# A change to a kernel

A Trainium2 kernel in raw Bass. Each change is traced through the code before it is run; then its result is given, and at the end why.

## The inputs

The reference program's inputs, by name, type and shape:

~~~text
x: float32 [8, 128, 512]
itok_B_3_7: int32 [8]
itok_Bx16_0_63: int32 [8, 16]
itok_B_207_1644: int32 [8]
L0_cond_A: float32 [8, 512, 16]
L0_cond_B: float32 [8, 16, 512]
L0_attn_weight_qkv: float32 [6144, 512]
L0_attn_weight_proj: float32 [512, 4096]
L0_cond2_Wq: float32 [4096, 512]
L0_cond2_Wk: float32 [1024, 512]
L0_cond2_Wv: float32 [1024, 512]
L0_cond2_Wo: float32 [512, 4096]
L0_cond2_q_norm_w: float32 [128]
L0_cond2_k_norm_w: float32 [128]
L0_cond2_k_cache: float32 [64, 32, 8, 128]
L0_cond2_v_cache: float32 [64, 32, 8, 128]
L0_ffn_W_base: float32 [512, 512]
L0_ffn_b_base: float32 [512]
L0_ffn_W_gate: float32 [8, 512]
L0_ffn_A: float32 [8, 16, 512]
L0_ffn_B: float32 [8, 512, 16]
~~~

## The kernel

This version passes the check below. Parts that the changes do not touch are left out, as marked.

~~~python
from contextlib import ExitStack
import numpy as np
import concourse.bass as bass
from concourse import mybir
F32 = mybir.dt.float32
F32R = mybir.dt.float32r
BF16 = mybir.dt.bfloat16
I32 = mybir.dt.int32
U32 = mybir.dt.uint32
ALU = mybir.AluOpType
ACT = mybir.ActivationFunctionType
AX = mybir.AxisListType
P = 128
N = 8
HID = 512
NC_ = HID // P
R = 16
G = 8
HG = 4
NH = G * HG
PAGE = 32
CACHED = 512
KC = CACHED // P
KEYS = CACHED + P
E = 8
# ... lines 26 to 29 left out
QW = HG * P
PW = QW + 2 * P
TILES_W = 10
# ... lines 33 to 35 left out
def block_program(nc, x, ids_adapter, table_pages, cache_len, lora_a, lora_b, w_qkv, w_proj, wq, wk, wv, wo,
# ... lines 37 to 40 left out
    with ctx:
        def at(name, shape, dt, kb):
            return nc.alloc_sbuf_tensor_at(name, shape, dt, offset=base0 + int(kb * KB))
        def sem(name):
            return ctx.enter_context(nc.semaphore(name))
# ... lines 46 to 48 left out
        xin = at("xin", [P, N, HID], F32, 40)
# ... lines 50 to 78 left out
        wo_hi = at("wo_hi", [P, 2, HG, HID], F32R, 48)
        wo_lo = at("wo_lo", [P, 2, HG, HID], F32R, 64)
# ... lines 81 to 85 left out
        qT_hi = at("qT_hi", [P, QW], F32R, 114)
        qT_lo = at("qT_lo", [P, QW], F32R, 116)
        rope_a = at("rope_a", [P, HG + 1, P], F32, 118)
        rope_b = at("rope_b", [P, HG + 1, P], F32, 120.5)
        kT_hi = at("kT_hi", [P, 2, KEYS], F32R, 123)
        kT_lo = at("kT_lo", [P, 2, KEYS], F32R, 128)
        wa_hi = at("wa_hi", [P, 2, NC_, PW], F32R, 136)
        wa_lo = at("wa_lo", [P, 2, NC_, PW], F32R, 160)
        wtile = at("wtile", [P, 2, HID], F32, 184)
        kraw = at("kraw", [P, 2, KC, P], F32, 188)
        vraw = at("vraw", [P, 2, KC, P], F32, 192)
        tab = at("tab", [P, 2, 4, P], F32, 196)
        mask = at("mask", [P, 2, KEYS], BF16, 200)
# ... lines 99 to 121 stand in the diff
        SM = 206.0
        blockmask = at("blockmask", [P, N], F32, SM)
# ... lines 124 to 143 left out
        ps_a = ctx.enter_context(nc.psum_tensor("ps_a", [P, 2 * HID], F32))
        ps_b = ctx.enter_context(nc.psum_tensor("ps_b", [P, 2 * HID], F32))
        ps_t = [ctx.enter_context(nc.psum_tensor(f"ps_t{i}", [P, HID], F32)) for i in range(2)]
        ps_q = ctx.enter_context(nc.psum_tensor("ps_q", [P, HID], F32))
        ps_o = ctx.enter_context(nc.psum_tensor("ps_o", [P, HID], F32))
# ... lines 149 to 156 left out
        x_in = [sem(f"x_in{i}") for i in range(2)]
# ... lines 158 to 173 left out
        tb = sem("tb")
        sin_ok = sem("sin_ok")
        tab_out = sem("tab_out")
        idx_ok = sem("idx_ok")
# ... lines 178 to 185 left out
        y_full = sem("y_full")
        y_done = sem("y_done")
        y_red = sem("y_red")
        fv_full = sem("fv_full")
# ... lines 190 to 196 left out
        zt_done = sem("zt_done")
        out2_full = sem("out2_full")
        out2_done = sem("out2_done")
        xres_in = [sem(f"xres_in{i}") for i in range(2)]
        x2_out = [sem(f"x2_out{i}") for i in range(2)]
        x2t_full = sem("x2t_full")
        x2t_hi = sem("x2t_hi")
        x2t_lo = sem("x2t_lo")
# ... lines 205 to 208 left out
        init3 = sem("init3")
        t_full = sem("t_full")
        t_hi = sem("t_hi")
        t_lo = sem("t_lo")
        s_full = sem("s_full")
        s_read = sem("s_read")
# ... lines 215 to 219 left out
        akv_full = sem("akv_full")
# ... lines 221 to 237 left out
        vc_lo = sem("vc_lo")
        pv_full = sem("pv_full")
        o_hi = sem("o_hi")
        o_lo = sem("o_lo")
        f_full = sem("f_full")
# ... lines 243 to 250 stand in the diff
        g_full = sem("g_full")
        gm = sem("gm")
# ... lines 253 to 255 left out
        ht_full = sem("ht_full")
# ... lines 257 to 261 left out
        x2b = sem("x2b")
        eb_ok = sem("eb_ok")
# ... lines 264 to 272 stand in the diff
        assert PER_G % 2 == 0
# ... lines 274 to 280 stand in the diff
        PAIRS = [(s, tp) for s in range(N) for tp in range(s // 2 + 1)]
        def y_bank(s, end):
            if end:
                return ps_a[:, (s % 2) * HID:(s % 2 + 1) * HID]
            return ps_o if s % 2 == 0 else ps_q
        def w_dst(wa, wo_t, wpar, t):
            one = bass.ds(wpar, 1)
            if t < 6:
                return wa[:, one, :, t * P:(t + 1) * P].rearrange("p a c m -> p (a c) m")
            return wo_t[:, one, :, (t - 6) * P:(t - 5) * P].rearrange("p a h m -> p (a h) m")
        def hi_lo_target(name, g, kpar1, lo):
# ... lines 292 to 298 left out
            if name[0] == "D":
                h = int(name[1])
                return pT[:, 0:KC, h * P:(h + 1) * P], HID
            return w_dst((wa_hi, wa_lo)[lo], (wo_hi, wo_lo)[lo], (g + 1) % 2, int(name[1:])), HID
        def wait_alone(eng, s, value):
            eng.wait_ge(s, value)
            eng.sem_inc(waits_alone, 1)
        block = ctx.enter_context(nc.Block())
# ... lines 307 to 321 stand in the diff
                sp.dma_start(bsel[R * n:R * n + R, :],
                             lora_b[bass.ds(a_id, 1), :, :].rearrange("a r i -> (a r) i")).then_inc(lora_in, 16)
# ... lines 324 to 341 left out
            def load_tables(n, par):
                sp.dma_start(tab[:, par, :, :].rearrange("p a d -> p (a d)"), tab_d[n]).then_inc(tab_in[par], 16)
                sp.dma_start(mask[:, par, 0:CACHED], mask_d[n]).then_inc(tab_in[par], 16)
            def load_wtile(g, t, slot):
                if t < HG:
                    src = wq[bass.ds(g * QW + t * P, P), :]
                elif t == HG:
                    src = wk[bass.ds(g * P, P), :]
                elif t == HG + 1:
                    src = wv[bass.ds(g * P, P), :]
# ... lines 352 to 359 stand in the diff
                        sp.dma_start(mask_d[n], maskall[:, n, :]).then_inc(tab_out, 16)
                sp.wait_ge(out2_done, s + 1)
                sp.dma_start(x2_d[s], x2sb[:, s % 2, :]).then_inc(x2_out[s % 2], 16)
                if s + 2 < N:
                    sp.dma_start(xres[:, s % 2, :], x[s + 2]).then_inc(xres_in[s % 2], 16)
                if s == 5:
# ... lines 366 to 376 stand in the diff
                if not last and n == 0:
                    wait_alone(sp, t_full, base)
                    load_wtile(g + 1, 0, 0)
                    load_wtile(g + 1, 1, 1)
                for name in groups_of(n, last):
                    if name[0] == "W" and int(name[1:]) + 2 < TILES_W:
                        t = int(name[1:])
                        wait_alone(sp, t_full, base + t_index(n, name, last)[0] + 1)
                        load_wtile(g + 1, t + 2, t % 2)
                if not (last and n >= N - 2):
                    wait_alone(sp, s_read, J * 4 + 4 + 2)
                    load_tables((n + 2) % N, n % 2)
            with sp.Fori(0, G - 1) as g:
                for n in range(N):
# ... lines 391 to 404 stand in the diff
                sp.dma_start(x2r[:, n, :], x2_d[n]).then_inc(x2r_in[n], 16)
            for n in range(N):
                sp.wait_ge(fin_done, n + 1)
                sp.dma_start(out[n], fin[:, n % 2, :]).then_inc(fin_out[n % 2], 16)
                if n + 2 < N:
                    sp.dma_start(x2r[:, n % 2, :], x2_d[n + 2]).then_inc(x2r_in[n % 2], 16)
# ... lines 411 to 413 left out
        def _(pool):
            pool.memset(ident[:], 0.0).then_inc(ident_ok, 1)
# ... lines 416 to 467 left out
            def step(g, n, last):
# ... lines 469 to 474 left out
                idx = idx_a if n < N - 2 else idx_b
# ... lines 476 to 484 left out
                if more:
                    wait_alone(pool, vc_lo, J + 1)
# ... lines 487 to 498 left out
            with pool.Fori(0, G - 1) as g:
                for n in range(N):
# ... lines 501 to 513 stand in the diff
        def mm3(pe, o, l_hi, l_lo, r_hi, r_lo, start, stop):
            pe.matmul(o, l_hi, r_lo, start=start, stop=False)
# ... lines 516 to 518 left out
        def _(pe):
            pe.wait_ge(ident_ok, 2)
            for n in range(N):
                pe.wait_ge(x_in[n // 4], 16)
                if n >= 2:
                    pe.wait_ge(xt_act if n % 2 == 0 else xt_dve, n // 2)
                for c in range(NC_):
                    mm = pe.transpose(ps_t[n % 2][:, c * P:(c + 1) * P], xin[:, n, c * P:(c + 1) * P], ident[:])
                mm.then_inc(xt_full, 1)
            pe.wait_ge(lora_in, 32 * N)
            for c in range(NC_):
                mm = pe.transpose(ps_q[:, c * P:(c + 1) * P], bsel[:, c * P:(c + 1) * P], ident[:])
# ... lines 531 to 534 left out
            for h in range(2):
                for c in range(NC_):
                    mm = pe.matmul(ps_a[:, h * HID:(h + 1) * HID], bselT[:, c, :],
# ... lines 538 to 549 left out
                def transposed(i, srcs):
                    pe.wait_ge(t2_done, t0 + i + 1)
                    for c, src in enumerate(srcs):
                        mm = pe.transpose(ps_t[i % 2][:, c * P:(c + 1) * P], src, ident[:])
                    return mm.then_inc(t2_full, 1)
# ... lines 555 to 615 left out
            def z_transposes(k):
                pe.wait_ge(z_done, k + 1)
                for half in range(2):
                    if k >= 1:
                        pe.wait_ge(zt_done, 2 * (k - 1) + half + 1)
                    for i in range(4):
                        g = 4 * half + i
                        mm = pe.transpose(ps_t[half][:, i * P:(i + 1) * P],
# ... lines 624 to 626 left out
            def z_products(k):
                s, tp = PAIRS[k]
                o = ps_o if s % 2 == 0 else ps_q
                if tp == 0 and s >= 2:
                    pe.wait_ge(out2_done, s - 1)
                for g in range(G):
                    if g % 4 == 0:
                        pe.wait_ge(zt_done, 2 * k + g // 4 + 1)
                    mm = pe.matmul(o[:, :], zT_ring[:, k % 2, g, :], fold_v[:, tp, g, :],
                                   start=(tp == 0 and g == 0), stop=(tp == s // 2 and g == G - 1))
                if tp == s // 2:
                    mm.then_inc(out2_full, 1)
            def x2_transposes(s):
                pe.wait_ge(out2_done, s + 1)
                if s >= 2:
                    pe.wait_ge(x2t_lo, s - 1)
                for c in range(NC_):
# ... lines 644 to 649 stand in the diff
                    z_transposes(k + 1)
                z_products(k)
# ... lines 652 to 658 stand in the diff
                for o, i in outs_ins:
                    mm = pe.transpose(ps_t[bank][:, o * P:(o + 1) * P], i, ident[:])
                return mm.then_inc(t_full, 1)
            def w_tile(idx, bank, t, arrivals):
                pe.wait_ge(wt_in[t % 2], arrivals)
                transposed(idx, bank, [(c, wtile[:, t % 2, c * P:(c + 1) * P]) for c in range(NC_)])
            def k_group(idx, bank, g, n):
                pe.wait_ge(kg_in[n % 2], (g * 4 + n // 2 + 1) * 64)
                transposed(idx, bank, [(c, kraw[:, n % 2, c, :]) for c in range(KC)])
            def project_q(n, wpar, cs):
                for c in cs:
                    wh, wl = (w[:, bass.ds(wpar, 1), c, 0:QW].rearrange("p a m -> p (a m)") for w in (wa_hi, wa_lo))
                    mm = mm3(pe, ps_q[:, :], x2T_hi[:, c, n, :], x2T_lo[:, c, n, :], wh, wl, c == 0, c == NC_ - 1)
                if cs[-1] == NC_ - 1:
                    mm.then_inc(aq_full, 1)
            def project_kv(n, wpar):
                for c in range(NC_):
                    wh, wl = (w[:, bass.ds(wpar, 1), c, QW:PW].rearrange("p a m -> p (a m)") for w in (wa_hi, wa_lo))
# ... lines 677 to 692 stand in the diff
            def values(cs, own_group, last_head_group):
                for c in cs:
                    if c == 0:
                        pe.wait_ge(t_lo, last_head_group + 1 + 2)
                    if c == KC:
                        pe.wait_ge(t_lo, own_group + 1 + 2)
                    mm = mm3(pe, ps_o[:, :], v_hi[:, c, :], v_lo[:, c, :], pT_hi[:, c, :], pT_lo[:, c, :],
                             c == 0, c == KC)
                if cs[-1] == KC:
                    mm.then_inc(pv_full, 1)
            def out_proj(wpar, heads):
                for h in heads:
                    wh, wl = (w[:, bass.ds(wpar, 1), h, :].rearrange("p a m -> p (a m)") for w in (wo_hi, wo_lo))
                    mm = mm3(pe, ps_o[:, :], oT_hi[:, h, :], oT_lo[:, h, :], wh, wl, h == 0, h == HG - 1)
# ... lines 707 to 712 stand in the diff
                par = n % 2
                names = groups_of(n, last)
                first = first and n == 0
                nxt = not (last and n == N - 1)
# ... lines 717 to 720 left out
                def idx(name):
                    i, bank = t_index(n, name, last)
                    return base + i, bank
                def scores(h):
                    pe.wait_ge(s_read, J * 4 + h + 1)
# ... lines 726 to 730 left out
                    mm3(pe, s[:, CACHED:KEYS], qT_hi[:, q], qT_lo[:, q], kT_hi[:, par, CACHED:KEYS],
                        kT_lo[:, par, CACHED:KEYS], True, True).then_inc(s_full, 1)
                def probs_group(h):
                    pe.wait_ge(p_dve if h < 2 else p_act, J * 2 + h % 2 + 1)
                    transposed(*idx(f"D{h}"), [(c, sm[:, h, c * P:(c + 1) * P]) for c in range(KC)])
                pe.wait_ge(t_lo, start + (2 if first else 0))
# ... lines 737 to 745 stand in the diff
                    values(range(KC + 1), start - 1, start - 2)
                if nxt:
                    k_group(*idx("K"), g + (n == N - 1), n1)
                    pe.wait_ge(rq_done, J + 1)
                    pe.wait_ge(sqq_done, (J + 1) * HG + 1)
                    if n == N - 1:
                        pe.wait_ge(t_lo, base + t_index(6, "W9", last)[0] + 1 + 2)
# ... lines 753 to 778 left out
                if nxt:
                    pe.wait_ge(s_read, J * 4 + 4 + 2)
                    own_k(J + 1)
                transposed(*idx("DS"), [(h, sm[:, h, CACHED:KEYS]) for h in range(HG)])
            for n in range(N):
                step(0, n, True, False)
            with pe.Fori(1, G - 1) as g:
                for n in range(N):
# ... lines 787 to 819 stand in the diff
                if n >= 2:
                    pe.wait_ge(fin_done, n - 1)
                    pe.wait_ge(hw_done, n - 1)
                for c in range(NC_):
# ... lines 824 to 831 stand in the diff
                    pe.wait_ge(ht_done, n)
                pe.transpose(ps_q[:, 0:P], hw[:, n % 2, :, :].rearrange("p e r -> p (e r)"), ident[:]
                             ).then_inc(ht_full, 1)
                pe.wait_ge(ht_done, n + 1)
# ... lines 836 to 847 stand in the diff
            for n in range(0, N, 2):
                act.wait_ge(xt_full, n + 1)
                act.activation(xT[:, :, n, :], ps_t[0][:, :].rearrange("p (c b) -> p c b", c=NC_), ACT.Copy
                               ).then_inc(xt_act, 1)
            act.wait_ge(xt_dve, N // 2)
            act.sem_inc(t2_done, 2)
            act.sem_inc(fv_even, 1)
# ... lines 855 to 861 left out
            def part_a(g, old=True):
                def copy_group(i):
                    act.wait_ge(t2_full, g * 10 + i + 1)
                    if i < 6:
                        dst, src = wT[:, i, :, :], ps_t[i % 2][:, :].rearrange("p (c b) -> p c b", c=NC_)
                    else:
                        dst, src = wpT[:, i - 6, :], ps_t[i % 2][:, :]
# ... lines 869 to 882 left out
            def soft_exp(i):
                s0, count = SOFT[i]
# ... lines 885 to 892 left out
            for h in range(HG):
                act.wait_ge(fv_full, (G - 1) * 4 + h + 1)
# ... lines 895 to 897 left out
            def x2_hi(s):
                act.wait_ge(x2t_full, s + 1)
                act.activation(x2T_hi[:, :, s, :],
                               ps_b[:, (s % 2) * HID:(s % 2 + 1) * HID].rearrange("p (c b) -> p c b", c=NC_),
                               ACT.Copy).then_inc(x2t_hi, 1)
            for k in range(len(PAIRS)):
# ... lines 904 to 906 left out
                    soft_exp(2)
# ... lines 908 to 919 stand in the diff
                if len(dst.shape) == 3:
                    src = src.rearrange("p (c m) -> p c m", c=dst.shape[1])
                act.activation(dst, src, ACT.Copy).then_inc(t_hi, 1)
            def copy_kv(J):
                act.wait_ge(akv_full, J + 1)
                act.activation(kvown[:, :, :].rearrange("p a d -> p (a d)"), ps_o[:, 0:2 * P], ACT.Copy
# ... lines 926 to 930 left out
            def own_k_hi(J, par):
                act.wait_ge(kt_full, J + 1)
                act.activation(kT_hi[:, par, CACHED:KEYS], ps_k, ACT.Copy).then_inc(kt_hi, 1)
            def squares_q(J, par, heads=range(HG)):
                for h in heads:
                    if h == 0:
                        act.wait_ge(ro_ab, (J + 1) * 3)
                    act.wait_ge(sqq_done, J * HG + h + 1)
# ... lines 939 to 955 stand in the diff
                base = g * PER_G + PRO
                names = groups_of(n, last)
                nxt = not (last and n == N - 1)
# ... lines 959 to 964 stand in the diff
                    act.wait_ge(s_read, J * 4 + h + 1 + 2)
                    act.activation(sm[:, h, :], sm[:, h, :], ACT.Exp, bias=mn[:, h:h + 1], scale=-1.0,
                                   accum_out=den[:, h:h + 1]).then_inc(e_done, 1)
                def own_v_hi():
                    act.wait_ge(kv_copied, J + 1)
                    act.wait_ge(pv_full, J + 1)
                    act.activation(v_hi[:, KC, :], kvown[:, 1, :], ACT.Copy).then_inc(vs_hi, 1)
# ... lines 972 to 978 stand in the diff
                exponentials(1)
                if len(w) > 1:
                    group(w[1])
                if not first:
                    output_hi(J)
# ... lines 984 to 1007 left out
            with act.Fori(1, G - 1) as g:
                for n in range(N):
# ... lines 1010 to 1036 stand in the diff
                act.activation(routes[:, n % 2, 0, :], ps_b[:, (n % 2) * HID + P:(n % 2) * HID + P + E], ACT.Exp,
                               bias=route1[:, n % 2, 0:1], accum_out=route1[:, n % 2, 1:2]).then_inc(ge, 1)
            def hw_copy(n):
# ... lines 1040 to 1047 stand in the diff
                    hw_copy(n - 1)
            hw_copy(N - 1)
        @block.vector
        def _(dve):
# ... lines 1052 to 1207 left out
            def tables():
                dve.wait_ge(sin_ok, 2)
                for which, w in ((0, qn_b), (2, kn_b)):
                    for half in range(2):
                        wh = w[:, 64 * half:64 * half + 64].unsqueeze(1).broadcast_to([P, N, 64])
                        dve.tensor_tensor(tabs[:, :, which, 64 * half:64 * half + 64], cos_t[:], wh, ALU.mult
                                          ).then_inc(tb, 1)
                    dve.scalar_tensor_tensor(out=tabs[:, :, which + 1, 0:64], in0=sin_t[:], scalar=-1.0,
                                             in1=w[:, 64:128].unsqueeze(1).broadcast_to([P, N, 64]),
                                             op0=ALU.mult, op1=ALU.mult).then_inc(tb, 1)
                    dve.tensor_tensor(tabs[:, :, which + 1, 64:128], sin_t[:],
                                      w[:, 0:64].unsqueeze(1).broadcast_to([P, N, 64]), ALU.mult).then_inc(tb, 1)
                for n in range(N):
                    dve.tensor_scalar(maskall[:, n, :], keyidx[:], len_f[:, n:n + 1], MASKED, ALU.is_ge, ALU.mult
                                      ).then_inc(tb, 1)
                assert TB_ANGLES + 8 + N == TB_ALL
# ... lines 1224 to 1231 left out
            z_pair(3)
            soft_sum(2)
# ... lines 1234 to 1255 stand in the diff
            dve.sem_inc(f_done, 1)
            def copy_lo(idx, bank, hi, lo, width=HID):
                dve.wait_ge(t_hi, idx + 1)
                src = ps_t[bank][:, 0:width]
                if len(hi.shape) == 3:
                    src = src.rearrange("p (c m) -> p c m", c=hi.shape[1])
                dve.tensor_tensor(lo, src, hi.bitcast(F32), ALU.subtract).then_inc(t_lo, 1)
            def rope_q_parts(J, par):
# ... lines 1264 to 1267 left out
                dve.tensor_tensor(rope_a[:, 0:HG, :], q, ta, ALU.mult).then_inc(ro_ab, 1)
# ... lines 1269 to 1281 left out
            def rope_k(J, par):
# ... lines 1283 to 1293 left out
                dve.tensor_tensor(rope_a[:, HG, :], rope_a[:, HG, :], rope_b[:, HG, :], ALU.add).then_inc(rk_done, 1)
            tab_g = [0, 0]
# ... lines 1296 to 1326 stand in the diff
                def least(h):
                    wait_alone(dve, s_full, J * 4 + h + 1)
# ... lines 1329 to 1331 left out
                    dve.tensor_tensor_reduce(out=sm[:, h, :], in0=ps_s[h % 2][:, 0:KEYS], in1=mask[:, par, :],
                                             scale=qs[:, par, h:h + 1], scalar=3.0e38, op0=ALU.add, op1=ALU.min,
                                             accum_out=mn[:, h:h + 1]).then_inc(s_read, 1)
# ... lines 1335 to 1337 left out
                def normalise(h):
                    reciprocal(h)
# ... lines 1340 to 1346 stand in the diff
                    group(w[0])
                normalise(0)
# ... lines 1349 to 1351 left out
                if not (first and n < 1):
# ... lines 1353 to 1372 left out
                    group("q")
                group("D3")
# ... lines 1375 to 1380 stand in the diff
                for n in range(N):
                    step(g, n, False, False)
            for n in range(N):
                step(G - 1, n, False, True)
            add_output(G * N - 1, N - 2)
# ... lines 1386 to 1468 left out
~~~

## The check

Each version is built for the chip and then run in the instruction-level simulator with its race detector on. The run must end, and the outputs must be finite and agree with the reference within bounds. A version can fail by a data race, a semaphore race, a deadlock, NaN or inf, wrong values, a read of memory that it has not written, or a refusal by the build. The simulator fills memory that was never written with NaN and refuses most reads of bytes that still belong to an earlier tile.

## Change 1, to the kernel above

~~~diff
--- before.py
+++ after.py
@@ -99,23 +99,25 @@
         v_hi = at("v_hi", [P, KC + 1, P], F32R, 202.5)
         v_lo = at("v_lo", [P, KC + 1, P], F32R, 133)
         squares = at("squares", [P, P], F32, 135.5)
+        w0raw_a = at("w0raw_a", [P, 6, HID], F32, 148)
+        w0raw_b = at("w0raw_b", [P, HG, HID], F32, 172)
         wbraw = at("wbraw", [P, NC_, HID], F32, 136)
         earaw = at("earaw", [P, HID], F32, 144)
         gateraw = at("gateraw", [E, HID], F32, 146)
-        ebraw = at("ebraw", [P, E, NC_, R], F32, 148)
-        wbT = at("wbT", [P, NC_, HID], F32, 150)
-        gaT = at("gaT", [P, NC_, P + E], F32, 158)
-        ebT = at("ebT", [P, HID], F32, 161)
-        yT = at("yT", [P, 2, NC_, P], F32, 163)
-        hw = at("hw", [P, 2, E, R], F32, 167)
-        hwT = at("hwT", [P, 2, P], F32, 168)
-        bias_b = at("bias_b", [P, HID], F32, 169)
-        x2r = at("x2r", [P, 2, HID], F32, 171)
-        fin = at("fin", [P, 2, HID], F32, 175)
+        ebraw = at("ebraw", [P, E, NC_, R], F32, 160)
+        ebj = at("ebj", [P, NC_, E, R], F32, 162)
+        wbT = at("wbT", [P, NC_, HID], F32, 164)
+        gaT = at("gaT", [P, NC_, P + E], F32, 48)
+        ebT = at("ebT", [P, HID], F32, 50.5)
+        bias_b = at("bias_b", [P, HID], F32, 53)
+        x2r = at("x2r", [P, 2, HID], F32, 64)
+        fin = at("fin", [P, 2, HID], F32, 68)
+        yT = at("yT", [P, 2, NC_, P], F32, 148)
+        hw = at("hw", [P, 2, E, R], F32, 152)
+        hwT = at("hwT", [P, 2, P], F32, 153)
         routes = at("routes", [P, 2, 8, E], F32, 179)
         pairs = at("pairs", [P, 2, 4, E, E], F32, 179.5)
         route1 = at("route1", [P, 2, 4], F32, 181.5)
-        ebj = at("ebj", [P, NC_, E, R], F32, 32 - 16)
         before = at("before", [P, E, E], F32, 182)
         ident = at("ident", [P, P], F32, 205)
         zl = at("zl", [P, N, R], F32, 205.5)
@@ -243,8 +245,12 @@
         f_done = sem("f_done")
         ix_ok = sem("ix_ok")
         lw_in = sem("lw_in")
-        lt_full = sem("lt_full")
-        lt_done = sem("lt_done")
+        bias_in = sem("bias_in")
+        base_full = sem("base_full")
+        w0_in = sem("w0_in")
+        w0_full = sem("w0_full")
+        w0_hi = sem("w0_hi")
+        w0_lo = sem("w0_lo")
         x2r_in = [sem(f"x2r_in{i}") for i in range(2)]
         yt_full = sem("yt_full")
         yt_done = sem("yt_done")
@@ -264,9 +270,12 @@
         waits_alone = sem("waits_alone")
         W_FIRST = {0: 0, 1: 1, 2: 3, 3: 4, 4: 6, 5: 7, 6: 9}
         W_COUNT = {0: 1, 1: 2, 2: 1, 3: 2, 4: 1, 5: 2, 6: 1, 7: 0}
-        PRO = TILES_W + 2
+        PRO = HG + 2
         def groups_of(n, last):
-            w = [] if last else [f"W{W_FIRST[n] + i}" for i in range(W_COUNT[n])] if W_COUNT[n] else []
+            if last:
+                w = [f"L{i}" for i in range(7) if i // 2 + 1 == n]
+            else:
+                w = [f"W{W_FIRST[n] + i}" for i in range(W_COUNT[n])] if W_COUNT[n] else []
             nxt = not (last and n == N - 1)
             return w + ["K"] * nxt + ["D0", "D1", "D2"] + ["q"] * nxt + ["D3", "DS"]
         PER_G = sum(len(groups_of(n, False)) for n in range(N))
@@ -274,7 +283,11 @@
         def t_index(n, name, last):
             i = sum(len(groups_of(m, last)) for m in range(n)) + groups_of(n, last).index(name)
             return i, (PRO + i) % 2
-        LATE_DMAS = 3 + E + 1
+        END = (G - 1) * PER_G + PRO + sum(len(groups_of(n, True)) for n in range(N))
+        def yt_bank(n):
+            return ps_t[(END + n) % 2]
+        LATE_DMAS = 3 + E
+        K_W0 = 9
         TB_ALL = 32
         TB_ANGLES = 16
         SOFT = [(0, 2), (2, 2), (4, 4)]
@@ -307,15 +320,15 @@
         @block.sync
         def _(sp):
             sp.dma_start(id_sb[:], ids_adapter.rearrange("(o n) -> o n", o=1)).then_inc(id_in, 16)
+            for h in range(2):
+                sp.dma_start(xin[:, 4 * h:4 * h + 4, :], x[4 * h:4 * h + 4].rearrange("n b i -> b n i")
+                             ).then_inc(x_in[h], 16)
             sp.dma_start(len_i[:], cache_len.rearrange("(o n) -> o n", o=1).broadcast_to([P, N])).then_inc(small_in, 16)
             sp.dma_start(freqs[:], freq_d.broadcast_to([P, 64])).then_inc(small_in, 16)
             sp.dma_start(qn_b[:], q_norm.rearrange("(o d) -> o d", o=1).broadcast_to([P, P])).then_inc(small_in, 16)
             sp.dma_start(kn_b[:], k_norm.rearrange("(o d) -> o d", o=1).broadcast_to([P, P])).then_inc(small_in, 16)
             sp.dma_start(pages[:], table_pages.rearrange("(o n) k -> o (n k)", o=1).broadcast_to([P, N * 16])
                          ).then_inc(pages_in, 16)
-            for h in range(2):
-                sp.dma_start(xin[:, 4 * h:4 * h + 4, :], x[4 * h:4 * h + 4].rearrange("n b i -> b n i")
-                             ).then_inc(x_in[h], 16)
             sp.wait_ge(id_in, 16)
             for n in range(N):
                 a_id = sp.value_load(id_sb[0:1, n:n + 1], min_val=0, max_val=7)
@@ -352,8 +365,13 @@
                 else:
                     src = wo[(t - 6) * P:(t - 5) * P, bass.ds(g * QW, QW)]
                 sp.dma_start(wtile[:, slot, :], src).then_inc(wt_in[slot], 16)
+            sp.wait_ge(y_full, 8 * G)
+            sp.wait_ge(fv_full, HG * G)
+            sp.dma_start(w0raw_a[:, 0:HG, :], wq[0:QW, :].rearrange("(t p) i -> p t i", p=P)).then_inc(w0_in, 16)
+            sp.dma_start(w0raw_a[:, HG, :], wk[0:P, :]).then_inc(w0_in, 16)
+            sp.dma_start(w0raw_a[:, HG + 1, :], wv[0:P, :]).then_inc(w0_in, 16)
             for s in range(N):
-                if s == 2:
+                if s == 3:
                     sp.wait_ge(tb, TB_ALL)
                     for n in range(N):
                         sp.dma_start(tab_d[n], tabs[:, n, :, :].rearrange("p a d -> p (a d)")).then_inc(tab_out, 16)
@@ -366,11 +384,8 @@
                     sp.wait_ge(tab_out, 32 * N)
                     load_tables(0, 0)
                     load_tables(1, 1)
-                    load_wtile(0, 0, 0)
-                    load_wtile(0, 1, 1)
-            for t in range(2, TILES_W):
-                sp.wait_ge(t_full, t - 1)
-                load_wtile(0, t, t % 2)
+                    sp.wait_ge(idx_ok, 5)
+                    sp.dma_start(w0raw_b[:], wo[:, 0:QW].rearrange("(t p) e -> p t e", p=P)).then_inc(w0_in, 16)
             def step(g, n, last):
                 J = g * N + n
                 base = g * PER_G + PRO
@@ -391,14 +406,17 @@
                     step(g, n, False)
             for n in range(N):
                 step(G - 1, n, True)
-            sp.wait_ge(f_full, N * G)
-            sp.dma_start(wbraw[:], w_base.rearrange("(t p) i -> p t i", p=P)).then_inc(lw_in, 16)
-            sp.dma_start(earaw[:], ex_a.rearrange("e r i -> (e r) i")).then_inc(lw_in, 16)
-            sp.dma_start(gateraw[:], w_gate).then_inc(lw_in, 16)
-            for e in range(E):
-                sp.dma_start(ebraw[:, e, :, :].rearrange("p j r -> p (j r)"),
-                             ex_b[e].rearrange("(p j) r -> p (j r)", j=NC_)).then_inc(lw_in, 16)
-            sp.dma_start(bias_b[:], b_base.rearrange("(o i) -> o i", o=1).broadcast_to([P, HID])).then_inc(lw_in, 16)
+                if n == 0:
+                    sp.wait_ge(akv_full, N * (G - 1))
+                    sp.dma_start(wbraw[:], w_base.rearrange("(t p) i -> p t i", p=P)).then_inc(lw_in, 16)
+                    sp.dma_start(earaw[:], ex_a.rearrange("e r i -> (e r) i")).then_inc(lw_in, 16)
+                    sp.dma_start(gateraw[:], w_gate).then_inc(lw_in, 16)
+                    for e in range(E):
+                        sp.dma_start(ebraw[:, e, :, :].rearrange("p j r -> p (j r)"),
+                                     ex_b[e].rearrange("(p j) r -> p (j r)", j=NC_)).then_inc(lw_in, 16)
+                    sp.wait_ge(f_full, N * (G - 1))
+                    sp.dma_start(bias_b[:], b_base.rearrange("(o i) -> o i", o=1).broadcast_to([P, HID])
+                                 ).then_inc(bias_in, 16)
             for i in range(2):
                 sp.wait_ge(x2_out[i], 16 * (N // 2))
             for n in range(2):
@@ -501,13 +519,16 @@
                     step(g, n, False)
             for n in range(N):
                 step(G - 1, n, True)
+                if n == 0:
+                    pool.wait_ge(lw_in, 16 * LATE_DMAS)
+                    pool.tensor_copy(ebj[:, :, :, :], ebraw[:, :, :, :].rearrange("p e j r -> p j e r")
+                                     ).then_inc(eb_ok, 1)
             pool.wait_ge(f_full, N * G)
             pool.memset(before[:], 1.0).then_inc(bias_ok, 1)
             pool.wait_ge(bias_ok, 1)
             pool.affine_select(out=before[:], in_=before[:], compare_op=ALU.is_gt, fill=0.0, base=0,
                                pattern=[[1, E], [-1, E]], channel_multiplier=0).then_inc(bias_ok, 1)
-            pool.wait_ge(lw_in, 16 * LATE_DMAS)
-            pool.tensor_copy(ebj[:, :, :, :], ebraw[:, :, :, :].rearrange("p e j r -> p j e r")).then_inc(eb_ok, 1)
+            pool.wait_ge(bias_in, 16)
             for n in range(N):
                 pool.wait_ge(x2r_in[n % 2], 16 * (n // 2 + 1))
                 pool.tensor_tensor(x2r[:, n % 2, :], x2r[:, n % 2, :], bias_b[:], ALU.add).then_inc(x2b, 1)
@@ -644,6 +665,16 @@
                     mm = pe.transpose(ps_b[:, (s % 2) * HID + c * P:(s % 2) * HID + (c + 1) * P],
                                       x2sb[:, s % 2, c * P:(c + 1) * P], ident[:])
                 mm.then_inc(x2t_full, 1)
+            def w0_transposes(t):
+                if t == 0:
+                    pe.wait_ge(w0_in, 48)
+                    pe.wait_ge(y_done, 8 * G + 2)
+                if t >= 2:
+                    pe.wait_ge(w0_lo, t - 1)
+                for c in range(NC_):
+                    mm = pe.transpose(ps_a[:, (t % 2) * HID + c * P:(t % 2) * HID + (c + 1) * P],
+                                      w0raw_a[:, t, c * P:(c + 1) * P], ident[:])
+                mm.then_inc(w0_full, 1)
             z_transposes(0)
             for k in range(len(PAIRS)):
                 if k + 1 < len(PAIRS):
@@ -652,7 +683,8 @@
                 s, tp = PAIRS[k]
                 if tp == 0 and s >= 1:
                     x2_transposes(s - 1)
-            x2_transposes(N - 1)
+                if 0 <= k - K_W0 < 6:
+                    w0_transposes(k - K_W0)
             pe.sem_inc(pv_full, 1)
             def transposed(idx, bank, outs_ins):
                 pe.wait_ge(t_lo, idx + 1)
@@ -677,16 +709,18 @@
                     mm = mm3(pe, ps_o[:, 0:2 * P], x2T_hi[:, c, n, :], x2T_lo[:, c, n, :], wh, wl,
                              c == 0, c == NC_ - 1)
                 mm.then_inc(akv_full, 1)
-            pe.wait_ge(zt_done, 2 * len(PAIRS))
-            for t in range(TILES_W):
-                w_tile(t, t % 2, t, 16 * (t // 2 + 1))
-            pe.wait_ge(x2t_lo, N)
-            pe.wait_ge(t_lo, 2 + TILES_W)
+            pe.wait_ge(w0_lo, 6)
+            pe.wait_ge(x2t_lo, 1)
+            pe.wait_ge(out2_done, N - 1)
+            project_kv(0, 0)
+            x2_transposes(N - 1)
             project_q(0, 0, range(NC_))
-            project_kv(0, 0)
-            k_group(TILES_W, TILES_W % 2, 0, 0)
+            pe.wait_ge(w0_in, 64)
+            for t in range(HG):
+                transposed(t, t % 2, [(c, w0raw_b[:, t, c * P:(c + 1) * P]) for c in range(NC_)])
+            k_group(HG, HG % 2, 0, 0)
             pe.wait_ge(rq_done, 1)
-            transposed(TILES_W + 1, (TILES_W + 1) % 2, [(h, rope_a[:, h, :]) for h in range(HG)])
+            transposed(HG + 1, (HG + 1) % 2, [(h, rope_a[:, h, :]) for h in range(HG)])
             def own_k(J):
                 pe.wait_ge(rk_done, J + 1)
                 pe.transpose(ps_k, rope_a[:, HG, :], ident[:]).then_inc(kt_full, 1)
@@ -707,6 +741,22 @@
                 if heads[-1] == HG - 1:
                     mm.then_inc(f_full, 1)
             own_k(0)
+            def late_group(i, bank, t):
+                if t == 0:
+                    pe.wait_ge(lw_in, 16 * LATE_DMAS)
+                if t < NC_:
+                    transposed(i, bank, [(c, wbraw[:, t, c * P:(c + 1) * P]) for c in range(NC_)])
+                elif t == 4:
+                    transposed(i, bank, [(c, earaw[:, c * P:(c + 1) * P]) for c in range(NC_)])
+                elif t == 5:
+                    pe.wait_ge(t_lo, i + 1)
+                    for c in range(NC_):
+                        mm = pe.transpose(ps_t[bank][:, c * P:c * P + E], gateraw[:, c * P:(c + 1) * P],
+                                          ident[0:E, 0:E])
+                    mm.then_inc(t_full, 1)
+                else:
+                    pe.wait_ge(eb_ok, 1)
+                    transposed(i, bank, [(j, ebj[:, j, :, :].rearrange("p e r -> p (e r)")) for j in range(NC_)])
             def step(g, n, first, last):
                 J = g * N + n
                 base = g * PER_G + PRO
@@ -737,9 +787,11 @@
                 scores(0)
                 scores(1)
                 for name in names:
+                    if name[0] == "L":
+                        late_group(*idx(name), int(name[1:]))
                     if name[0] == "W":
                         t = int(name[1:])
-                        w_tile(*idx(name), t, (g + 1) * (16 * TILES_W // 2) + 16 * (t // 2 + 1))
+                        w_tile(*idx(name), t, g * (16 * TILES_W // 2) + 16 * (t // 2 + 1))
                 if not first:
                     pe.wait_ge(f_done, J)
                     pe.wait_ge(vc_lo, J)
@@ -787,33 +839,14 @@
                     step(g, n, False, False)
             for n in range(N):
                 step(G - 1, n, False, True)
-            end = (G - 1) * PER_G + PRO + sum(len(groups_of(n, True)) for n in range(N))
-            pe.wait_ge(f_done, G * N)
-            pe.wait_ge(vc_lo, G * N)
-            values(range(KC + 1), end - 1, end - 2)
-            pe.wait_ge(o_lo, G * N)
-            out_proj((G - 1) % 2, range(HG))
-            pe.wait_ge(lw_in, 16 * (3 + E + 1))
-            pe.wait_ge(t_lo, 2 + PRO + PER_G * (G - 1) + sum(len(groups_of(n, True)) for n in range(N)))
-            def late(i, outs_ins, k=P, m=P):
-                if i >= 2:
-                    pe.wait_ge(lt_done, i - 1)
-                for o, src in outs_ins:
-                    mm = pe.transpose(ps_t[i % 2][0:m, o * P:o * P + k], src, ident[0:k, 0:k])
-                mm.then_inc(lt_full, 1)
-            for ot in range(NC_):
-                late(ot, [(c, wbraw[:, ot, c * P:(c + 1) * P]) for c in range(NC_)])
-            late(4, [(c, earaw[:, c * P:(c + 1) * P]) for c in range(NC_)])
-            late(5, [(c, gateraw[:, c * P:(c + 1) * P]) for c in range(NC_)], k=E)
-            pe.wait_ge(eb_ok, 1)
-            late(6, [(j, ebj[:, j, :, :].rearrange("p e r -> p (e r)")) for j in range(NC_)])
-            pe.wait_ge(lt_done, 7)
-            pe.wait_ge(f_done, N * G + 1)
             def y_transposes(n):
+                pe.wait_ge(f_done, N * (G - 1) + n + 2)
+                if n < 2:
+                    pe.wait_ge(t_lo, END + n + 1)
                 if n >= 2:
                     pe.wait_ge(yt_done, n - 1)
                 for c in range(NC_):
-                    mm = pe.transpose(ps_t[n % 2][:, c * P:(c + 1) * P], y[:, n, c * P:(c + 1) * P], ident[:])
+                    mm = pe.transpose(yt_bank(n)[:, c * P:(c + 1) * P], y[:, n, c * P:(c + 1) * P], ident[:])
                 mm.then_inc(yt_full, 1)
             def base_and_gate(n):
                 pe.wait_ge(yt_done, n + 1)
@@ -824,8 +857,9 @@
                     pe.matmul(ps_b[:, (n % 2) * HID:(n % 2) * HID + P + E], yT[:, n % 2, c, :], gaT[:, c, :],
                               start=(c == 0), stop=(c == NC_ - 1)).then_inc(g_full, 1)
                 for c in range(NC_):
-                    pe.matmul(ps_a[:, (n % 2) * HID:(n % 2 + 1) * HID], yT[:, n % 2, c, :], wbT[:, c, :],
-                              start=(c == 0), stop=False)
+                    mm = pe.matmul(ps_a[:, (n % 2) * HID:(n % 2 + 1) * HID], yT[:, n % 2, c, :], wbT[:, c, :],
+                                   start=(c == 0), stop=False)
+                mm.then_inc(base_full, 1)
             def experts(n):
                 pe.wait_ge(hw_done, n + 1)
                 if n >= 1:
@@ -836,12 +870,19 @@
                 pe.matmul(ps_a[:, (n % 2) * HID:(n % 2 + 1) * HID], hwT[:, n % 2, :], ebT[:, :],
                           start=False, stop=True).then_inc(d_full, 1)
             y_transposes(0)
-            for n in range(N):
+            pe.wait_ge(f_done, G * N)
+            pe.wait_ge(vc_lo, G * N)
+            values(range(KC + 1), END - 1, END - 2)
+            y_transposes(1)
+            pe.wait_ge(s_read, G * N * HG + 2)
+            base_and_gate(0)
+            pe.wait_ge(o_lo, G * N)
+            out_proj((G - 1) % 2, range(HG))
+            for n in range(1, N):
                 if n + 1 < N:
                     y_transposes(n + 1)
                 base_and_gate(n)
-                if n >= 1:
-                    experts(n - 1)
+                experts(n - 1)
             experts(N - 1)
         @block.scalar
         def _(act):
@@ -908,12 +949,19 @@
                 s, tp = PAIRS[k]
                 if tp == 0 and s >= 2:
                     x2_hi(s - 2)
-                if k == 1:
+                if 0 <= k - K_W0 < 6:
+                    t = k - K_W0
+                    if t == 0:
+                        act.wait_ge(tb, TB_ALL)
+                    act.wait_ge(w0_full, t + 1)
+                    act.activation(w_dst(wa_hi, wo_hi, 0, t),
+                                   ps_a[:, (t % 2) * HID:(t % 2 + 1) * HID].rearrange("p (c m) -> p c m", c=NC_),
+                                   ACT.Copy).then_inc(w0_hi, 1)
+                if k == 2:
                     act.wait_ge(tb, TB_ANGLES)
                     act.activation(sin_t[:], sin_t[:], ACT.Sin).then_inc(sin_ok, 1)
                     act.activation(cos_t[:], cos_t[:], ACT.Sin).then_inc(sin_ok, 1)
             x2_hi(N - 2)
-            x2_hi(N - 1)
             def copy_hi(idx, bank, dst, width=HID):
                 act.wait_ge(t_full, idx + 1)
                 src = ps_t[bank][:, 0:width]
@@ -939,17 +987,34 @@
                     act.activation(squares[:], ps_q[:, h * P:(h + 1) * P], ACT.Square, accum_out=ss[:, par, h:h + 1]
                                    ).then_inc(sqq_done, 1)
             act.sem_inc(sqq_done, 1)
-            for t in range(TILES_W):
-                copy_hi(t, t % 2, w_dst(wa_hi, wo_hi, 0, t))
             copy_kv(0)
             square_k(0, 0)
+            x2_hi(N - 1)
+            for t in range(HG):
+                copy_hi(t, t % 2, w_dst(wa_hi, wo_hi, 0, 6 + t))
+            for i in range(2):
+                act.wait_ge(x2_out[i], 16 * (N // 2))
             squares_q(0, 0)
-            copy_hi(TILES_W, TILES_W % 2, kT_hi[:, 0, 0:CACHED])
-            copy_hi(TILES_W + 1, (TILES_W + 1) % 2, qT_hi[:, :])
+            copy_hi(HG, HG % 2, kT_hi[:, 0, 0:CACHED])
+            copy_hi(HG + 1, (HG + 1) % 2, qT_hi[:, :])
             own_k_hi(0, 0)
             def output_hi(count):
                 act.wait_ge(pv_full, count + 1)
                 act.activation(oT_hi[:, :, :].rearrange("p h m -> p (h m)"), ps_o[:, :], ACT.Copy).then_inc(o_hi, 1)
+            def late_copy(idx, bank, i):
+                act.wait_ge(t_full, idx + 1)
+                b = ps_t[bank]
+                if i < 4:
+                    dst, src = wbT[:, :, i * P:(i + 1) * P], b[:, :].rearrange("p (c m) -> p c m", c=NC_)
+                elif i == 4:
+                    dst, src = gaT[:, :, 0:P], b[:, :].rearrange("p (c m) -> p c m", c=NC_)
+                elif i == 5:
+                    dst = gaT[:, :, P:P + E]
+                    src = b[:, :].rearrange("p (c m) -> p c m", c=NC_)[:, :, 0:E]
+                else:
+                    dst = ebT[:, :].rearrange("p (o j) -> p j o", j=NC_)
+                    src = b[:, :].rearrange("p (j o) -> p j o", j=NC_)
+                act.activation(dst, src, ACT.Copy).then_inc(t_hi, 1)
             def step(g, n, first, last):
                 first = first and n == 0
                 J = g * N + n
@@ -959,6 +1024,9 @@
                 kpar1 = 1 - n % 2
                 def group(name):
                     i, bank = t_index(n, name, last)
+                    if name[0] == "L":
+                        late_copy(base + i, bank, int(name[1:]))
+                        return
                     dst, width = hi_lo_target(name, g, kpar1, 0)
                     copy_hi(base + i, bank, dst, width)
                 def exponentials(h):
@@ -972,7 +1040,7 @@
                 def normalise(h):
                     act.wait_ge(r_done, J * 4 + h + 1)
                     act.activation(sm[:, h, :], sm[:, h, :], ACT.Copy, scale=rd[:, h:h + 1]).then_inc(p_act, 1)
-                w = [m for m in names if m[0] == "W"]
+                w = [m for m in names if m[0] in "WL"]
                 exponentials(0)
                 if w:
                     group(w[0])
@@ -1010,27 +1078,12 @@
                     step(g, n, False, False)
             for n in range(N):
                 step(G - 1, n, False, True)
-            output_hi(G * N)
-            for i in range(7):
-                act.wait_ge(lt_full, i + 1)
-                b = ps_t[i % 2]
-                if i < 4:
-                    dst, src = wbT[:, :, i * P:(i + 1) * P], b[:, :].rearrange("p (c m) -> p c m", c=NC_)
-                elif i == 4:
-                    dst, src = gaT[:, :, 0:P], b[:, :].rearrange("p (c m) -> p c m", c=NC_)
-                elif i == 5:
-                    dst = gaT[:, :, P:P + E]
-                    src = b[:, :].rearrange("p (c m) -> p c m", c=NC_)[:, :, 0:E]
-                else:
-                    dst = ebT[:, :].rearrange("p (o j) -> p j o", j=NC_)
-                    src = b[:, :].rearrange("p (j o) -> p j o", j=NC_)
-                act.activation(dst, src, ACT.Copy).then_inc(lt_done, 1)
             def y_copy(n):
                 act.wait_ge(yt_full, n + 1)
                 if n >= 2:
                     act.wait_ge(g_full, NC_ * (n - 1))
-                    act.wait_ge(ht_full, n - 1)
-                act.activation(yT[:, n % 2, :, :].rearrange("p c m -> p (c m)"), ps_t[n % 2][:, :], ACT.Copy
+                    act.wait_ge(base_full, n - 1)
+                act.activation(yT[:, n % 2, :, :].rearrange("p c m -> p (c m)"), yt_bank(n)[:, :], ACT.Copy
                                ).then_inc(yt_done, 1)
             def gate_exp(n):
                 act.wait_ge(gm, n + 1)
@@ -1040,8 +1093,10 @@
                 act.wait_ge(ht_full, n + 1)
                 act.activation(hwT[:, n % 2, :], ps_q[:, 0:P], ACT.Copy).then_inc(ht_done, 1)
             y_copy(0)
+            output_hi(G * N)
+            y_copy(1)
             for n in range(N):
-                if n + 1 < N:
+                if 2 <= n + 1 < N:
                     y_copy(n + 1)
                 gate_exp(n)
                 if n >= 1:
@@ -1234,22 +1289,23 @@
             for k in range(len(PAIRS)):
                 if 4 <= k + 2 < len(PAIRS):
                     z_pair(k + 2)
-                if k == 0:
-                    angles()
-                if k == 1:
-                    tables()
                 s, tp = PAIRS[k]
                 if tp == 0 and s >= 2:
                     x2_low(s - 2)
                 if tp == s // 2:
                     x2_sum(s)
+                if k == 1:
+                    angles()
+                if k == 3:
+                    tables()
+                if 0 <= k - K_W0 < 6:
+                    t = k - K_W0
+                    dve.wait_ge(w0_hi, t + 1)
+                    dve.tensor_tensor(w_dst(wa_lo, wo_lo, 0, t),
+                                      ps_a[:, (t % 2) * HID:(t % 2 + 1) * HID].rearrange("p (c m) -> p c m", c=NC_),
+                                      w_dst(wa_hi, wo_hi, 0, t).bitcast(F32), ALU.subtract).then_inc(w0_lo, 1)
             x2_low(N - 2)
             x2_low(N - 1)
-            for i in range(2):
-                dve.wait_ge(x2_out[i], 16 * (N // 2))
-            dve.wait_ge(x2t_full, N)
-            dve.memset(y[:], 0.0).then_inc(init3, 1)
-            dve.wait_ge(init3, 1)
             dve.wait_ge(zt_done, 2 * len(PAIRS))
             dve.sem_inc(t_lo, 2)
             dve.sem_inc(s_read, 2)
@@ -1296,31 +1352,41 @@
             def tab_count(J, par):
                 g, n = tab_g
                 return (g * 4 + n // 2 + 1) * 32
-            for t in range(TILES_W):
-                copy_lo(t, t % 2, w_dst(wa_hi, wo_hi, 0, t), w_dst(wa_lo, wo_lo, 0, t))
             rope_q_parts(0, 0)
             rope_q(0)
+            for t in range(HG):
+                copy_lo(t, t % 2, w_dst(wa_hi, wo_hi, 0, 6 + t), w_dst(wa_lo, wo_lo, 0, 6 + t))
             rope_k(0, 0)
-            copy_lo(TILES_W, TILES_W % 2, kT_hi[:, 0, 0:CACHED], kT_lo[:, 0, 0:CACHED])
-            copy_lo(TILES_W + 1, (TILES_W + 1) % 2, qT_hi[:, :], qT_lo[:, :])
+            for i in range(2):
+                dve.wait_ge(x2_out[i], 16 * (N // 2))
+            dve.wait_ge(x2t_full, N)
+            copy_lo(HG, HG % 2, kT_hi[:, 0, 0:CACHED], kT_lo[:, 0, 0:CACHED])
+            copy_lo(HG + 1, (HG + 1) % 2, qT_hi[:, :], qT_lo[:, :])
             own_k_lo(0, 0)
             def output_lo(count):
                 dve.wait_ge(o_hi, count)
                 dve.tensor_tensor(oT_lo[:, :, :].rearrange("p h m -> p (h m)"), ps_o[:, :],
                                   oT_hi[:, :, :].rearrange("p h m -> p (h m)").bitcast(F32), ALU.subtract
                                   ).then_inc(o_lo, 1)
-            def add_output(count, m):
+            def add_output(count, m, new=False):
                 dve.wait_ge(f_full, count)
-                dve.tensor_tensor(y[:, m, :], ps_o[:, :], y[:, m, :], ALU.add).then_inc(f_done, 1)
+                if new:
+                    dve.tensor_copy(y[:, m, :], ps_o[:, :]).then_inc(f_done, 1)
+                else:
+                    dve.tensor_tensor(y[:, m, :], ps_o[:, :], y[:, m, :], ALU.add).then_inc(f_done, 1)
             def step(g, n, first, last):
                 J = g * N + n
                 base = g * PER_G + PRO
                 par = n % 2
                 names = groups_of(n, last)
                 nxt = not (last and n == N - 1)
-                w = [m for m in names if m[0] == "W"]
+                w = [m for m in names if m[0] in "WL"]
                 def group(name):
                     i, bank = t_index(n, name, last)
+                    if name[0] == "L":
+                        dve.wait_ge(t_hi, base + i + 1)
+                        dve.sem_inc(t_lo, 1)
+                        return
                     hi, width = hi_lo_target(name, g, 1 - par, 0)
                     lo, _ = hi_lo_target(name, g, 1 - par, 1)
                     copy_lo(base + i, bank, hi, lo, width)
@@ -1340,7 +1406,9 @@
                     dve.wait_ge(r_done, J * 4 + h + 1)
                     dve.tensor_scalar(sm[:, h, :], sm[:, h, :], rd[:, h:h + 1], None, ALU.mult).then_inc(p_dve, 1)
                 if not (first and n < 2):
-                    add_output(J - 1, (n - 2) % N)
+                    add_output(J - 1, (n - 2) % N, first)
+                if first and n == 3:
+                    dve.wait_ge(init3, 1)
                 least(0)
                 least(1)
                 if w:
@@ -1375,6 +1443,8 @@
                 if nxt:
                     own_k_lo(J + 1, 1 - par)
                 group("DS")
+                if first and n == 2:
+                    dve.memset(y[:, N - 2:N, :], 0.0).then_inc(init3, 1)
             for n in range(N):
                 step(0, n, True, False)
             with dve.Fori(1, G - 1) as g:
~~~

### Trace

1. Hunks in order.
- SBUF map: w0raw_a, w0raw_b added; ebraw, ebj, wbT, gaT, ebT, bias_b, x2r, fin, yT, hw, hwT moved.
- Semaphores: lt_full and lt_done dropped; bias_in, base_full, w0_* added.
- Groups: PRO 12 to 6; L0..L6 in the last round; END, yt_bank, LATE_DMAS 11, K_W0 9.
- SP: x loads earlier; weights of round 0 loaded whole; late loads after last step 0, bias on its own semaphore.
- Pool: ebj copy after last step 0.
- PE: w0_transposes in ps_a inside the pair loop; new prologue order; late_group; W arrivals one round lower; tail reordered.
- ACT: w0 hi copies, x2_hi(7) moved, late_copy, y_copy order.
- DVE: tables later, w0 low parts, y's full memset removed, first outputs copied, L groups only increment t_lo.

2. Space. wa_hi is 2*4*768*4 = 24 KiB, so parity 0 is 136-148 and parity 1 is 148-160; wa_lo is 160-172 and 172-184. w0raw_a (12 KiB) fills 148-160 and w0raw_b (8 KiB) 172-180, both parity 1, first overwritten by round-0 W groups for round 1. Those copies wait t_full from PE transposes issued after the w0 ones, and PE matmuls complete in program order (the Trainium skill's TensorE page). The early buffers beneath are left out; SP waits y_full 64, fv_full 32, later tab_out and idx_ok 5.

3. Late buffers. wbraw, earaw, gateraw cover 136-148; ebraw 160-162, ebj 162-164, wbT 164-172, all parity 0, last used by round 6. SP has passed s_read 56*4+6 and akv_full 56 at that point. The 56th key projection is item 55, and step-56 scores follow all item-55 projections on PE. gaT 48-50.125, ebT 50.5-52.5, bias_b 53-55 lie in wo_hi parity 0 (48-56); x2r and fin in wo_lo parity 0 (64-72). bias_b waits f_full 56, meaning item 55's out_proj has finished; x2r is later on SP. gaT is first written in step 59. yT, hw, hwT at 148-154 are written after yt_full 1, later on PE than item 63's projections. No overlap is live.

4. Does the pair loop jam? The 20 pairs have s=5 at k=9-11 and s=6 at 12-15. At k=9 PE ends with w0_transposes(0): w0_in 48, y_done 66. ACT waits tb 32, supplied by DVE at k=3, then w0_full 1; DVE waits w0_hi 1. PE at k=9 also needs out2_done 5 (DVE k=8) and x2t_lo 3 (DVE k=6). At k=11 PE waits w0_lo 1 before reusing bank 0; DVE gives it at k=9. At k=14 t=5 waits w0_lo 4. DVE does x2_sum(5) before low part 2, so out2_done 6 does not hang on it. The Sin path: DVE k=1 gives angles, ACT k=2, DVE k=3 tables. It runs forward.

5. Prologue banks. project_kv(0) writes ps_o after out2_done 7, so x2_sum(6) has read it; s=7 uses ps_q. x2_transposes(7) waits out2_done 8, after which project_q(0) takes ps_q. ACT runs copy_kv, square_k, x2_hi(7); DVE's x2_low(7) waits for that, and nothing printed on ACT before it needs a later DVE instruction.

6. Can rope_q(0), before copy_lo(0), deadlock with squares_q, now after four copy_hi? ACT's third copy needs t_full 3, PE needs t_lo 3, that is copy_lo(0). A cycle would need rope_q to wait on sqq_done. Its body is left out. It takes only J, while qs is indexed by par, and PE waits rq_done and sqq_done separately; nothing printed makes it wait on the squares. rope_k follows the four low copies. No printed cycle.

7. The removed block held memset, init3 wait and PE's x2t_lo 8. Does `dve.sem_inc(s_read, 2)` now pass x2_low(7), still reading ps_b? Scores also wait t_lo start+2, needing copy_lo(5), later on VectorE's strict FIFO. The same order covers x2T low parts of items 1-7. zt_done 40 still precedes the t_lo increment, so ps_t is free.

8. y without the memset. In round 0, n=2..7, add_output copies m=0..5 with counts 1..6. m=6,7 are zeroed after n=2, init3 is awaited at n=3, and they are first added in round 1 n=0,1 (counts 7, 8). Every slot is written before it is read. ACT and DVE wait x2_out before kT is written.

9. L groups: `dve.sem_inc(t_lo, 1)` is a sequencer increment; could it precede the previous DS copy's increment? For L0 ACT runs exponentials(0) first, which needs s_read J*4+3, so this step's least(0) is complete, and it is later than DS on DVE. t_hi therefore implies DS has incremented. L1 follows L0 with no low copy printed between. Counts hold: after index i, t_lo is i+3.

10. Values and shapes. L0-L3 are wbraw, L4 earaw, L5 gateraw [8,128] with ident[0:8,0:8], L6 ebj after eb_ok; reads on ACT match the columns written. lw_in is 16*11 = 176, matching 3+8 loads. Pool's wait needs only SP's step 56. w0raw_a order q, q, q, q, k, v matches w_dst t=0..5; w0raw_b is t=6..9. W arrivals in round g are g*80+16*(t//2+1), as round 0's wtile loads are gone. PER_G stays even, as its assert asks, so bank parity holds.

11. Tail. y_transposes(0) needs t_lo END+1 (index END-2, same bank) and f_done 58, item 56 added. n=1 needs END+2; n=7 needs 65. values waits f_done 64, given by add_output(63), and ps_o is then free. base_and_gate(0) waits s_read 258, so all scores in ps_a and ps_b are read. y_copy(2) waits g_full 4 and base_full 1, freeing yT slot 0. base_and_gate(2) wants fin_done 1 and hw_done 1; experts(0) ran at n=1. ACT order y_copy(0), output_hi, y_copy(1) matches PE's yt, values, yt.

12. Weighing: no fault survives. The riskiest new access is the L group's bare t_lo increment guarding the DS bank, closed by `act.wait_ge(s_read, J * 4 + h + 1 + 2)` ahead of late_copy. Residual risk lies in left-out early buffers beneath the new addresses and in rope_q's body. The forecast is that the check passes.

Verdict before the run: it passes the check (chance of passing: 74 in 100).

### Result

The version passed the check.

## Why change 1 passed

A near version failed with a data race:

~~~text
PsumBankConflict: PSUM bank conflict (core 0): PE WRITE(ps_t0) and the earlier Activation READ(ps_t0) both use PSUM bank 4, partitions 0-31, and nothing orders them: the earlier instruction is Activation instruction #1711 and engine PE is only synchronized with Activation instructions through #1710.
Prior Instruction I-8765 : ACT Activation wait:S[t_full]>=529 out=[dt.float32r@pT_hi_84_set+2048:[[2560, 128], [1, 512]]] in=[dt.float32@ps_t0_set:[[512, 128], [1, 512]], 0, 1, 0] func=ActivationFunctionType.Copy  update:S[t_hi]++1
[cut]
~~~

From that version to this one:

~~~diff
--- before.py
+++ after.py
@@ -284,4 +284,7 @@
             i = sum(len(groups_of(m, last)) for m in range(n)) + groups_of(n, last).index(name)
             return i, (PRO + i) % 2
+        END = (G - 1) * PER_G + PRO + sum(len(groups_of(n, True)) for n in range(N))
+        def yt_bank(n):
+            return ps_t[(END + n) % 2]
         LATE_DMAS = 3 + E
         K_W0 = 9
@@ -715,5 +718,5 @@
             pe.wait_ge(w0_in, 64)
             for t in range(HG):
-                transposed(t, t % 2, [(c, w0raw_b[:, c, t * P:(t + 1) * P]) for c in range(NC_)])
+                transposed(t, t % 2, [(c, w0raw_b[:, t, c * P:(c + 1) * P]) for c in range(NC_)])
             k_group(HG, HG % 2, 0, 0)
             pe.wait_ge(rq_done, 1)
@@ -837,13 +840,12 @@
             for n in range(N):
                 step(G - 1, n, False, True)
-            end = (G - 1) * PER_G + PRO + sum(len(groups_of(n, True)) for n in range(N))
             def y_transposes(n):
                 pe.wait_ge(f_done, N * (G - 1) + n + 2)
                 if n < 2:
-                    pe.wait_ge(t_lo, end + n + 1)
+                    pe.wait_ge(t_lo, END + n + 1)
                 if n >= 2:
                     pe.wait_ge(yt_done, n - 1)
                 for c in range(NC_):
-                    mm = pe.transpose(ps_t[n % 2][:, c * P:(c + 1) * P], y[:, n, c * P:(c + 1) * P], ident[:])
+                    mm = pe.transpose(yt_bank(n)[:, c * P:(c + 1) * P], y[:, n, c * P:(c + 1) * P], ident[:])
                 mm.then_inc(yt_full, 1)
             def base_and_gate(n):
@@ -871,5 +873,5 @@
             pe.wait_ge(f_done, G * N)
             pe.wait_ge(vc_lo, G * N)
-            values(range(KC + 1), end - 1, end - 2)
+            values(range(KC + 1), END - 1, END - 2)
             y_transposes(1)
             pe.wait_ge(s_read, G * N * HG + 2)
@@ -1082,5 +1084,5 @@
                     act.wait_ge(g_full, NC_ * (n - 1))
                     act.wait_ge(base_full, n - 1)
-                act.activation(yT[:, n % 2, :, :].rearrange("p c m -> p (c m)"), ps_t[n % 2][:, :], ACT.Copy
+                act.activation(yT[:, n % 2, :, :].rearrange("p c m -> p (c m)"), yt_bank(n)[:, :], ACT.Copy
                                ).then_inc(yt_done, 1)
             def gate_exp(n):
~~~

In the last round the tail reuses both transpose banks, so `y_transposes(0)` must land in the bank that its wait frees. PER_G is 66 and the last round has 61 groups, so END is 7*66 + 6 + 61 = 529, which is odd. The last group, "DS" of step 63, has index 528 and bank `(PRO + i) % 2` = 0.

`pe.wait_ge(t_lo, END + n + 1)` asks for 530 at n = 0. By the code's counts t_lo is i+3 after index i, so this covers index 527, in bank 1. `yt_bank(0)` is `ps_t[(END + n) % 2]`, bank 1; n = 1 waits 531, index 528, and uses bank 0.

The near version kept the same wait but wrote `ps_t[n % 2]`, bank 0. Its message names an ACT read of ps_t0 into pT_hi that waits `t_full` 529, which is index 528, the "DS" copy. The message does not print the PE write, but by the code it is `y_transposes(0)`: the next PE write to ps_t0 in that version, `y_transposes(2)`, waits `yt_done` 1, which ACT gives only after that copy. The diff's other change, the `w0raw_b` slice, decides which weights are transposed and has no part in this message. The message states the deciding rule: two engines on one bank with nothing ordering them. The Trainium skill's PSUM page also gives such an overlap as a hardware error. `y_copy` reads `yt_bank(n)` too, so reader and writer agree.

The trace in hindsight. The forecast was right. Step 11 decided it: "y_transposes(0) needs t_lo END+1 (index END-2, same bank)" holds, as index 527 and `yt_bank(0)` are both in bank 1. Step 12 put the riskiest access at the L groups' `t_lo` increment, though the near run broke at the tail bank. Step 2 left open the early buffers and step 6 the body of `rope_q`, both on left-out lines; the pass settles both for the simulator only, and no chip run is shown.

To carry over. When a tail reuses alternating banks under a wait counted from a running group index, compute that index's parity and check that the freed bank is the written one; where that wait leaves the last group uncovered, as here, a bank chosen by `n % 2` alone fits only when the total is even.
